# ScalarE turn order for the attention-transpose evacuation, and column layout of the packed QKV/output bias rows in the pipelined pre-LN layer kernel

A Trainium2 kernel in raw Bass, reviewed for correctness before it was run.

## The reference

~~~python
import numpy as np
import jax
import jax.numpy as jnp
def _softmax(x, axis=-1):
    return jax.nn.softmax(x, axis=axis)
def _gelu(x):
    return jax.nn.gelu(x, approximate=True)
def _silu(x):
    return jax.nn.silu(x)
def _sigmoid(x):
    return jax.nn.sigmoid(x)
def _layernorm(x, axis=-1, eps=1e-05):
    m = jnp.mean(x, axis=axis, keepdims=True)
    v = jnp.var(x, axis=axis, keepdims=True)
    return (x - m) / jnp.sqrt(v + eps)
def _scatter_add(tgt, idx, src, axis=0):
    return tgt.at[idx].add(src)
def _segment_sum(src, seg, n):
    return jax.ops.segment_sum(src, seg, n)
kernel_name = 'mk_seq_preln_d1_jaxref_r8_47c918'
def setup_inputs(seed: int=0):
    np.random.seed(seed)
    _w = jnp.asarray
    def _L0_attn_setup():
        import jax, jax.numpy as jnp
        import numpy as np
        import math
        N_HEADS = 16
        def rotate_half(x):
            x1 = x[..., :x.shape[-1] // 2]
            x2 = x[..., x.shape[-1] // 2:]
            return jnp.concatenate([-x2, x1], axis=-1)
        key = jax.random.key(seed)
        ks = jax.random.split(key, 3)
        B, S, D = (2, 256, 256)
        x = jax.random.normal(ks[0], (B, S, D), dtype=jnp.float32)
        w_qkv = jax.random.normal(ks[1], (D, 3 * D), dtype=jnp.float32) * (1.0 / math.sqrt(D))
        b_qkv = jnp.zeros((3 * D,), dtype=jnp.float32)
        w_o = jax.random.normal(ks[2], (D, D), dtype=jnp.float32) * (1.0 / math.sqrt(D))
        b_o = jnp.zeros((D,), dtype=jnp.float32)
        return {'x': x, 'w_qkv': w_qkv, 'b_qkv': b_qkv, 'w_o': w_o, 'b_o': b_o}
    _L0_attn_in = _L0_attn_setup()
    def _L0_ffn_setup():
        import jax, jax.numpy as jnp
        import numpy as np
        B, S, D_IN, D_OUT = (4, 256, 256, 256)
        EPS = 1e-10
        key = jax.random.key(seed)
        kx, kw, kb = jax.random.split(key, 3)
        x = jax.random.normal(kx, (B, S, D_IN), dtype=jnp.float32)
        weight = jax.random.normal(kw, (D_OUT, D_IN), dtype=jnp.float32) * 0.02
        bias = jax.random.normal(kb, (D_OUT,), dtype=jnp.float32) * 0.02
        return {'x': x, 'weight': weight, 'bias': bias}
    _L0_ffn_in = _L0_ffn_setup()
    _d = {'L0_attn_x': _L0_attn_in['x'], 'L0_attn_w_qkv': _L0_attn_in['w_qkv'], 'L0_attn_b_qkv': _L0_attn_in['b_qkv'], 'L0_attn_w_o': _L0_attn_in['w_o'], 'L0_attn_b_o': _L0_attn_in['b_o'], 'L0_ffn_weight': _L0_ffn_in['weight'], 'L0_ffn_bias': _L0_ffn_in['bias']}
    _x0 = _d['L0_attn_x']
    _d['L0_attn_x'] = jax.random.normal(jax.random.fold_in(jax.random.key(seed), 1), (8, 256, 256), dtype=_x0.dtype)
    del _x0
    return _d
def reference(L0_attn_x, L0_attn_w_qkv, L0_attn_b_qkv, L0_attn_w_o, L0_attn_b_o, L0_ffn_weight, L0_ffn_bias):
    def _L0_attn_ref(x, w_qkv, b_qkv, w_o, b_o):
        import jax, jax.numpy as jnp
        import numpy as np
        import math
        N_HEADS = 16
        def rotate_half(x):
            x1 = x[..., :x.shape[-1] // 2]
            x2 = x[..., x.shape[-1] // 2:]
            return jnp.concatenate([-x2, x1], axis=-1)
        B, S, D = x.shape
        H = N_HEADS
        hd = D // H
        qkv = x @ w_qkv + b_qkv
        qkv = qkv.reshape(B, S, H, 3 * hd).transpose(0, 2, 1, 3)
        q, k, v = jnp.split(qkv, 3, axis=-1)
        inv_freq = 1.0 / 10000.0 ** (jnp.arange(0, hd, 2, dtype=jnp.float32) / hd)
        t = jnp.arange(S, dtype=jnp.float32)
        freq = jnp.einsum('s,f->sf', t, inv_freq)
        emb = jnp.concatenate([freq, freq], axis=-1)[None, None]
        sin_cach = jnp.sin(emb)
        cos_cach = jnp.cos(emb)
        cos, sin = (sin_cach, cos_cach)
        q = q * cos + rotate_half(q) * sin
        k = k * cos + rotate_half(k) * sin
        logits = jnp.einsum('bhqd,bhkd->bhqk', q, k) / math.sqrt(hd)
        causal = jnp.tril(jnp.ones((S, S), dtype=bool))[None, None]
        logits = jnp.where(causal, logits, jnp.float32(-9000000000000000.0))
        score = jax.nn.softmax(logits, axis=-1)
        attn = jnp.einsum('bhqk,bhkd->bhqd', score, v)
        attn = attn.transpose(0, 2, 1, 3).reshape(B, S, D)
        return attn @ w_o + b_o
    def _L0_ffn_ref(x, weight, bias):
        import jax, jax.numpy as jnp
        import numpy as np
        B, S, D_IN, D_OUT = (4, 256, 256, 256)
        EPS = 1e-10
        scale = jnp.mean(jnp.abs(weight))
        w_t = jnp.clip(jnp.round(weight / (scale + EPS)), -1.0, 1.0)
        w_ste = weight + jax.lax.stop_gradient(w_t * scale - weight)
        return jnp.einsum('bsi,oi->bso', x, w_ste) + bias
    x = L0_attn_x
    x = x + _L0_attn_ref(_layernorm(x, axis=-1), L0_attn_w_qkv, L0_attn_b_qkv, L0_attn_w_o, L0_attn_b_o)
    x = x + _L0_ffn_ref(_layernorm(x, axis=-1), L0_ffn_weight, L0_ffn_bias)
    return x
_drawn_inputs = setup_inputs
def setup_inputs(seed=0):
    import zlib
    import numpy as np
    out = dict(_drawn_inputs(seed))
    spreads = {'L0_attn_b_qkv': (0.0, 0.1), 'L0_attn_b_o': (0.0, 0.1)}
    factors = {'L0_ffn_bias': 2.938}
    for name, (base, spread) in spreads.items():
        noise = np.random.default_rng([zlib.crc32(name.encode()), seed]).standard_normal(out[name].shape)
        drawn = base * np.exp(spread * noise) if base else spread * noise
        out[name] = jnp.asarray(drawn.astype(out[name].dtype))
    for name, factor in factors.items():
        out[name] = (out[name] * factor).astype(out[name].dtype)
    return out
~~~

## The kernel before

This version deadlocked:

~~~text
DeadlockException: Deadlock detected!
simulate(): machine quiescent with 18 timeline(s) still parked — deadlock:
  core 0 I-1794: parked on DeviceAcquire { device: Engine { engine: PE, component: WAIT_STAGE }, role: OTHER, parts: DeviceParts { mask: 65535, mode: 0 } }
  core 0 I-1794: parked on SemWait { wait: SyncWait { sync_type: semaphore, id: 147, ant_name: Some("exp_done"), wait_mode: sem_ge_reg, wait_value: None, wait_reg: Some("PE_tmp_1791") }, receive_overhead_ns: 29 }
  core 0 I-1795: parked on DeviceAcquire { device: Engine { engine: PE, component: WAIT_STAGE }, role: OTHER, parts: DeviceParts { mask: 65535, mode: 0 } }
  core 0 I-1796: parked on DeviceAcquire { device: Engine { engine: PE, component: WAIT_STAGE }, role: OTHER, parts: DeviceParts { mask: 65535, mode: 0 } }
  core 0 I-1797: parked on DeviceAcquire { device: Engine { engine: PE, component: WAIT_STAGE }, role: OTHER, parts: DeviceParts { mask: 65535, mode: 0 } }
  core 0 I-1799: parked on DeviceAcquire { device: Engine { engine: PE, component: WAIT_STAGE }, role: OTHER, parts: DeviceParts { mask: 65535, mode: 0 } }
  core 0 I-235: parked on SemWait { wait: SyncWait { sync_type: semaphore, id: 132, ant_name: Some("high_made"), wait_mode: sem_ge_reg, wait_value: None, wait_reg: Some("Pool_tmp_218") }, receive_overhead_ns: 35 }
  core 0 I-236: parked on DeviceAcquire { device: Engine { engine: Pool, component: WAIT_STAGE }, role: OTHER, parts: DeviceParts { mask: 65535, mode: 0 } }
[cut]
~~~

~~~python
from contextlib import ExitStack
import numpy as np
import concourse.bass as bass
from concourse import mybir
F32 = mybir.dt.float32
F32R = mybir.dt.float32r
BF16 = mybir.dt.bfloat16
ALU = mybir.AluOpType
ACT = mybir.ActivationFunctionType
AX = mybir.AxisListType
P = 128
B, S, D = 8, 256, 256
H, HD = 16, 16
T = S // P
C = D // P
HALF = HD // 2
QK = 2 * D
ROWS = 64
PROD = 3 * HD
PAIRS = H // 2
G = H // 4
VW = 32
FILLS = 3 * G
EPS = 1e-5
TERNARY_EPS = 1e-10
MASKED = -9e15
TAB_COS, TAB_SIN = 0, HD
TAB = HD + 2 * HD
C_TAB, C_ID, C_MASK, C_SEL, C_END = 0, T * TAB, T * TAB + P, T * TAB + 2 * P, T * TAB + 2 * P + 2
class Seq:
    def __init__(self, c, pair=0):
        self.c, self.pair, self.slot = c, pair, c % 2
    def number(self):
        return self.pair * 2 + self.c
    def count(self, per, n):
        least = per * self.c + n
        if isinstance(self.pair, int):
            return least
        assert least > 0
        return self.pair * (2 * per) + least
    def slot_count(self, per, n):
        least = per * (self.c // 2) + n
        if isinstance(self.pair, int):
            return least
        assert least > 0
        return self.pair * per + least
def wait(eng, sem, value):
    if not isinstance(value, int) or value > 0:
        eng.wait_ge(sem, value)
def wait_apart(eng, sem, value, passed):
    wait(eng, sem, value)
    if not isinstance(value, int):
        eng.sem_inc(passed, 1)
def spread(ap, axis, n):
    ap = ap.unsqueeze(axis)
    shape = list(ap.shape)
    shape[axis] = n
    return ap.to_broadcast(shape)
def layer_kernel(nc, x, w_qkv, b_qkv, w_o, b_o, w_f, b_f, consts, out):
    ctx = ExitStack()
    with ctx:
        def sb(name, shape, dt=F32):
            return ctx.enter_context(nc.sbuf_tensor(name, shape, dt))
        def sem(name):
            return ctx.enter_context(nc.semaphore(name))
        const = sb("const", [P, C_END])
        tab = const[:, C_TAB:C_ID].rearrange("p (t n) -> p t n", t=T)
        ident = const[:, C_ID:C_MASK]
        ident_bf = sb("ident_bf", [P, P], BF16)
        mask_bf = sb("mask_bf", [P, 4, P], BF16)
        wqkv = sb("wqkv", [P, C, 3 * D])
        wqk_h = sb("wqk_h", [P, C, QK], F32R)
        wqk_l = sb("wqk_l", [P, C, QK], F32R)
        wv_h = sb("wv_h", [P, C, D], F32R)
        wv_l = sb("wv_l", [P, C, D], F32R)
        wo = sb("wo", [P, C, D])
        wf = sb("wf", [P, C, D])
        wf_up = sb("wf_up", [P, C, D])
        wf_down = sb("wf_down", [P, C, D])
        wf_t = sb("wf_t", [P, C, D])
        wf_abs = sb("wf_abs", [P, 2])
        wf_scale = sb("wf_scale", [P, 4])
        ones = sb("ones", [P, P])
        bias = sb("bias", [2, 5 * D])
        bias_h = sb("bias_h", [2, 5 * D])
        bias_l = sb("bias_l", [2, 5 * D])
        bias_hr = sb("bias_hr", [2, 5 * D], F32R)
        bias_rows = sb("bias_rows", [2, 5 * D], F32R)
        ones_r = sb("ones_r", [2, P], F32R)
        xs = sb("xs", [P, B, T, D])
        stats = sb("stats", [P, T, 6])
        mean_var = sb("mean_var", [P, T, 2])
        rstd = sb("rstd", [P, 2, T])
        minus_half = sb("minus_half", [P, T])
        xn = sb("xn", [P, T, D])
        xn_h = sb("xn_h", [P, C, S], F32R)
        xn_l = sb("xn_l", [P, C, S], F32R)
        rope_c = sb("rope_c", [P, T, QK])
        rope_s = sb("rope_s", [P, T, QK])
        roped = sb("roped", [P, T, H, 2, HD])
        q_parts = sb("q_parts", [P, T, H, ROWS], F32R)
        k_parts = sb("k_parts", [P, T, H, ROWS], F32R)
        q_t = [sb(f"q_t{i}", [P, PAIRS, S], F32R) for i in range(2)]
        k_t = [sb(f"k_t{i}", [P, PAIRS, S], F32R) for i in range(2)]
        v = [sb(f"v{i}", [P, T, H, VW]) for i in range(2)]
        neg_max = sb("neg_max", [P, T, 2, PAIRS])
        max_parts = sb("max_parts", [P, T, 2, H], F32R)
        max_t = sb("max_t", [2 * H, S])
        probs = [sb(f"probs{i}", [P, FILLS // 2, 512]) for i in range(2)]
        o_t = [sb(f"o_t{i}", [P, 2, 512]) for i in range(2)]
        rsum = sb("rsum", [P, T, H])
        attn = sb("attn", [P, T, H, HD])
        attn_t = sb("attn_t", [P, C, S])
        x2 = sb("x2", [P, T, D])
        stats2 = sb("stats2", [P, T, 6])
        mean_var2 = sb("mean_var2", [P, T, 2])
        rstd2 = sb("rstd2", [P, 2, T])
        xn2 = sb("xn2", [P, T, D])
        xn2_t = sb("xn2_t", [P, C, S])
        y = sb("y", [P, B, T, D])
        def bank(name):
            return ctx.enter_context(nc.psum_tensor(name, [P, 512], F32))
        score_ps = [bank(f"score_ps{i}") for i in range(2)]
        scoret_ps = [bank(f"scoret_ps{i}") for i in range(2)]
        pv_ps = bank("pv_ps")
        a0_ps = bank("a0_ps")
        a1_ps = bank("a1_ps")
        c_ps = bank("c_ps")
        consts_in, wqkv_in, w_in, bias_in = (sem(n) for n in ("consts_in", "wqkv_in", "w_in", "bias_in"))
        x_in = [sem(f"x_in{i}") for i in range(3)]
        memsets = sem("memsets")
        dve_passed, pool_passed = sem("dve_passed"), sem("pool_passed")
        masks_made = sem("masks_made")
        wh_made, wl_made = sem("wh_made"), sem("wl_made")
        bias_h_made, bias_made = sem("bias_h_made"), sem("bias_made")
        wf_step, wf_sum_ps, wf_ready, wft_ps, wft_made = (
            sem(n) for n in ("wf_step", "wf_sum_ps", "wf_ready", "wft_ps", "wft_made"))
        stats_step = sem("stats_step")
        var_made = sem("var_made")
        rstd_step, rstd_made = sem("rstd_step"), sem("rstd_made")
        xn_made = sem("xn_made")
        xnt_ps = sem("xnt_ps")
        xnh_made, xnl_made = sem("xnh_made"), sem("xnl_made")
        qk_ps, v_ps = sem("qk_ps"), sem("v_ps")
        rope_mul = sem("rope_mul")
        rope_made = sem("rope_made")
        high_made, low_made = sem("high_made"), sem("low_made")
        v_made = sem("v_made")
        qkt_ps = sem("qkt_ps")
        qkt_even, qkt_odd = sem("qkt_even"), sem("qkt_odd")
        score_done = sem("score_done")
        max_done = sem("max_done")
        maxh_made, max_split = sem("maxh_made"), sem("max_split")
        maxt_ps, maxt_made = sem("maxt_ps"), sem("maxt_made")
        max_rows = [sem(f"max_rows{i}") for i in range(2)]
        scoret_done = sem("scoret_done")
        exp_done = sem("exp_done")
        causal_done = sem("causal_done")
        pv_done = sem("pv_done")
        o_made = sem("o_made")
        ot_ps = sem("ot_ps")
        rsum_made, attn_made = sem("rsum_made"), sem("attn_made")
        attnt_ps, attnt_made = sem("attnt_ps"), sem("attnt_made")
        proj_ps, x2_made = sem("proj_ps"), sem("x2_made")
        stats2_step, var2_made = sem("stats2_step"), sem("var2_made")
        rstd2_step, rstd2_made = sem("rstd2_step"), sem("rstd2_made")
        xn2_made, xn2t_ps, xn2t_made = sem("xn2_made"), sem("xn2t_ps"), sem("xn2t_made")
        ffn_ps, y_made = sem("ffn_ps"), sem("y_made")
        y_out = sem("y_out")
        LOOPS = (B - 2) // 2
        def turns(eng, turn):
            turn(Seq(0), None, None)
            turn(Seq(1), Seq(0), None)
            with eng.Fori(0, LOOPS) as pair:
                for u in range(2):
                    turn(Seq(2 + u, pair), Seq(1 + u, pair), Seq(u, pair))
            turn(None, Seq(B - 1), Seq(B - 2))
            turn(None, None, Seq(B - 1))
        def score_fill(n):
            r, m = n % 2, n // 2
            return (r, 0, range(4 * m, 4 * m + 4), P) if m < 2 else (r, 1, range(2 * m - 4, 2 * m - 2), S)
        def scoret_fill(n):
            r, octet, m = n % 2, n // (FILLS // 2), n % (FILLS // 2) // 2
            first = 4 * octet
            return r, m % 2, (range(first, first + 2), range(first, first + 4), range(first + 2, first + 4))[m]
        GROUP_FILLS = [range(0, 4), range(4, 6), range(6, 10), range(10, FILLS)]
        block = ctx.enter_context(nc.Block())
        @block.sync
        def _(sp):
            sp.dma_start(xs[:, 0], x[0].rearrange("(t p) d -> p t d", p=P)).then_inc(x_in[0], 16)
            sp.dma_start(const[:], consts).then_inc(consts_in, 16)
            sp.dma_start(wqkv[:], w_qkv.rearrange("(c p) n -> p c n", p=P)).then_inc(wqkv_in, 16)
            for part, b, n in ((0, b_qkv, 3 * D), (3 * D, b_o, D), (4 * D, b_f, D)):
                for r in range(2):
                    sp.dma_start(bias[r:r + 1, part:part + n], b.rearrange("(a n) -> a n", a=1)).then_inc(bias_in, 16)
            sp.dma_start(xs[:, 1], x[1].rearrange("(t p) d -> p t d", p=P)).then_inc(x_in[1], 16)
            sp.dma_start(wo[:], w_o.rearrange("(c p) n -> p c n", p=P)).then_inc(w_in, 16)
            sp.dma_start(wf[:], w_f.rearrange("(c p) n -> p c n", p=P)).then_inc(w_in, 16)
            for n in range(2, B):
                sp.dma_start(xs[:, n], x[n].rearrange("(t p) d -> p t d", p=P)).then_inc(x_in[2], 16)
            def turn(a, b, c):
                if b:
                    wait(sp, maxt_made, b.count(1, 1))
                    for part in range(2):
                        for r in range(2):
                            row = ROWS * r + PROD + part
                            src = part * H + r * PAIRS
                            sp.dma_start(q_t[b.slot][row:row + 1, :, :].bitcast(F32),
                                         max_t[src:src + PAIRS, :]).then_inc(max_rows[b.slot], 16)
                if c:
                    wait(sp, y_made, c.count(1, 1))
                    sp.dma_start(out[c.number()].rearrange("(t p) d -> p t d", p=P),
                                 y[:, c.number()]).then_inc(y_out, 16)
            turns(sp, turn)
            sp.wait_ge(y_out, 16 * B)
        @block.gpsimd
        def _(pool):
            nc.gpsimd.memset(minus_half[:], -0.5).then_inc(memsets, 1)
            nc.gpsimd.memset(ones[:], 1.0).then_inc(memsets, 1)
            nc.gpsimd.memset(ones_r[:].bitcast(F32), 1.0).then_inc(memsets, 1)
            for i in range(2):
                nc.gpsimd.memset(v[i][:, :, :, HD:VW], 1.0).then_inc(memsets, 1)
            nc.gpsimd.memset(q_parts[:, :, :, PROD:ROWS].bitcast(F32), 0.0).then_inc(memsets, 1)
            nc.gpsimd.memset(k_parts[:, :, :, PROD:PROD + 2].bitcast(F32), 1.0).then_inc(memsets, 1)
            nc.gpsimd.memset(k_parts[:, :, :, PROD + 2:ROWS].bitcast(F32), 0.0).then_inc(memsets, 1)
            def inverse_deviation(dst, mv, var_sem, step_sem, made_sem, s):
                wait_apart(pool, var_sem, s.count(1, 1), pool_passed)
                nc.gpsimd.tensor_scalar(dst[:, 0], mv[:, :, 1], 1.0, EPS, ALU.mult, ALU.add).then_inc(step_sem, 1)
                wait(pool, step_sem, s.count(1, 1))
                nc.gpsimd.tensor_tensor(dst[:, 1], dst[:, 0], minus_half[:], ALU.pow).then_inc(made_sem, 1)
            def rope_sum(a, t):
                wait(pool, rope_mul, a.count(2, t + 1))
                wait(pool, low_made, a.count(2, t - 1))
                for half in range(2):
                    dst = roped[:, t, :, :, half * HALF:(half + 1) * HALF].rearrange("p h w i -> p (h w) i")
                    cos = rope_c[:, t, half * D:(half + 1) * D].rearrange("p (n i) -> p n i", i=HALF)
                    sin = rope_s[:, t, half * D:(half + 1) * D].rearrange("p (n i) -> p n i", i=HALF)
                    last = nc.gpsimd.tensor_tensor(dst, cos, sin, ALU.add)
                    if half == 0:
                        last.then_inc(rope_made, 1)
                last.then_inc(rope_made, 1)
            def low_parts(a, t):
                wait(pool, high_made, a.count(2, t + 1))
                nc.gpsimd.tensor_tensor(q_parts[:, t, :, HD:2 * HD], roped[:, t, :, 0, :],
                                        q_parts[:, t, :, 0:HD].bitcast(F32), ALU.subtract)
                nc.gpsimd.tensor_tensor(k_parts[:, t, :, 2 * HD:PROD], roped[:, t, :, 1, :],
                                        k_parts[:, t, :, 0:HD].bitcast(F32), ALU.subtract).then_inc(low_made, 1)
            def causal(b, g):
                for n in GROUP_FILLS[g]:
                    wait_apart(pool, exp_done, b.count(FILLS, n + 1), pool_passed)
                    _, _, pairs = scoret_fill(n)
                    blk = probs[g // 2][:, n % 6, :].rearrange("p (h q) -> p h q", h=len(pairs))[:, :, 0:P]
                    nc.gpsimd.affine_select(out=blk, in_=blk, compare_op=ALU.is_ge, fill=0.0, base=0,
                                            pattern=[[0, blk.shape[1]], [1, P]],
                                            channel_multiplier=-1).then_inc(causal_done, 1)
            def turn(a, b, c):
                if a:
                    inverse_deviation(rstd, mean_var, var_made, rstd_step, rstd_made, a)
                    rope_sum(a, 0)
                    rope_sum(a, 1)
                    low_parts(a, 0)
                    low_parts(a, 1)
                if b:
                    causal(b, 0)
                    causal(b, 1)
                    if not c:
                        causal(b, 2)
                        causal(b, 3)
                if c:
                    inverse_deviation(rstd2, mean_var2, var2_made, rstd2_step, rstd2_made, c)
                if b and c:
                    causal(b, 2)
                    causal(b, 3)
            turns(pool, turn)
        @block.scalar
        def _(act):
            act.wait_ge(wqkv_in, 16)
            for c in range(C):
                w = wqkv[:, c, :].rearrange("p (h w s i) -> p h w s i", h=H, w=3, s=2)
                for s in range(2):
                    dst = wqk_h[:, c, s * D:(s + 1) * D].rearrange("p (h w i) -> p h w i", h=H, w=2)
                    nc.scalar.copy(dst, w[:, :, 0:2, s, :]).then_inc(wh_made, 1)
                nc.scalar.copy(wv_h[:, c, :].rearrange("p (h d) -> p h d", h=H),
                               wqkv[:, c, :].rearrange("p (h n) -> p h n", h=H)[:, :, 2 * HD:]).then_inc(wh_made, 1)
            act.wait_ge(bias_in, 16 * 6)
            nc.scalar.copy(bias_hr[:], bias[:]).then_inc(bias_h_made, 1)
            def max_t_copy(b):
                wait(act, maxt_ps, b.count(1, 1))
                if b.c >= 1 or not isinstance(b.pair, int):
                    before = Seq(b.c - 1, b.pair)
                    wait(act, max_rows[before.slot], before.slot_count(64, 64))
                nc.scalar.copy(max_t[:], a1_ps[0:2 * H, 0:S]).then_inc(maxt_made, 1)
            def high_parts(a, t):
                wait(act, rope_made, a.count(4, 2 * t + 2))
                wait(act, qkt_ps, a.count(8, 0))
                nc.scalar.copy(q_parts[:, t].rearrange("p h (r d) -> p h r d", r=4)[:, :, 0:3:2, :],
                               spread(roped[:, t, :, 0, :], 2, 2))
                nc.scalar.copy(k_parts[:, t, :, 0:2 * HD].rearrange("p h (r d) -> p h r d", r=2),
                               spread(roped[:, t, :, 1, :], 2, 2)).then_inc(high_made, 1)
            def qkt_copy(a, n):
                wait(act, qkt_ps, a.count(8, n + 1))
                dst = (q_t if n < 4 else k_t)[a.slot]
                src = a0_ps if n % 2 == 0 else a1_ps
                nc.scalar.copy(dst[:, 2 * (n % 4):2 * (n % 4) + 2, :].rearrange("p u s -> p (u s)"),
                               src[:]).then_inc(qkt_even if n % 2 == 0 else qkt_odd, 1)
            def exps(b, g):
                wait(act, pv_done, b.count(G, g - g % 2 - 2))
                for n in GROUP_FILLS[g]:
                    wait(act, scoret_done, b.count(FILLS, n + 1))
                    nc.scalar.activation(probs[g // 2][:, n % 6, :], scoret_ps[n % 2][:], ACT.Exp).then_inc(exp_done, 1)
            def turn(a, b, c):
                if b:
                    max_t_copy(b)
                if a:
                    wait(act, xnt_ps, a.count(1, 1))
                    wait(act, v_ps, a.count(1, 0))
                    nc.scalar.copy(xn_h[:].rearrange("p c s -> p (c s)"), a0_ps[:]).then_inc(xnh_made, 1)
                if c:
                    wait(act, attnt_ps, c.count(1, 1))
                    nc.scalar.copy(attn_t[:].rearrange("p c s -> p (c s)"), c_ps[:]).then_inc(attnt_made, 1)
                if a:
                    wait(act, v_ps, a.count(1, 1))
                    wait(act, pv_done, a.count(G, -G))
                    nc.scalar.copy(v[a.slot][:, :, :, 0:HD].rearrange("p t h d -> p (t h) d"),
                                   a1_ps[:].rearrange("p (n d) -> p n d", d=HD)).then_inc(v_made, 1)
                if b:
                    exps(b, 0)
                if a:
                    high_parts(a, 0)
                    high_parts(a, 1)
                if b:
                    exps(b, 1)
                if a:
                    wait(act, scoret_done, a.count(FILLS, -FILLS))
                    for n in (0, 1, 3):
                        qkt_copy(a, n)
                if b:
                    exps(b, 2)
                if a:
                    for n in (4, 6, 7):
                        qkt_copy(a, n)
                if c:
                    wait(act, xn2t_ps, c.count(1, 1))
                    nc.scalar.copy(xn2_t[:].rearrange("p c s -> p (c s)"), c_ps[:]).then_inc(xn2t_made, 1)
                if b:
                    exps(b, 3)
            turns(act, turn)
        @block.vector
        def _(dve):
            def normalise(dst, src, mv, rs, made):
                for t in range(T):
                    last = nc.vector.tensor_scalar(dst[:, t], src[t], mv[:, t, 0:1], rs[:, 1, t:t + 1],
                                                   ALU.subtract, ALU.mult)
                last.then_inc(made, 1)
            def statistics(s, st, mv, src, step, made):
                for t in range(T):
                    nc.vector.bn_stats(st[:, t], src[t]).then_inc(step, 1)
                for t in range(T):
                    wait_apart(dve, step, s.count(T, t + 1), dve_passed)
                    last = nc.vector.bn_aggr(mv[:, t], st[:, t])
                last.then_inc(made, 1)
            def x_tiles(a):
                return [xs[:, a.number(), t, :] for t in range(T)]
            def prepare():
                dve.wait_ge(wqkv_in, 16)
                for c in range(C):
                    w = wqkv[:, c, :].rearrange("p (h w s i) -> p h w s i", h=H, w=3, s=2)
                    for s in range(2):
                        dve.wait_ge(wh_made, 3 * c + s + 1)
                        view = dict(h=H, w=2)
                        nc.vector.tensor_tensor(
                            wqk_l[:, c, s * D:(s + 1) * D].rearrange("p (h w i) -> p h w i", **view),
                            w[:, :, 0:2, s, :],
                            wqk_h[:, c, s * D:(s + 1) * D].bitcast(F32).rearrange("p (h w i) -> p h w i", **view),
                            ALU.subtract).then_inc(wl_made, 1)
                    dve.wait_ge(wh_made, 3 * c + 3)
                    nc.vector.tensor_tensor(
                        wv_l[:, c, :].rearrange("p (h d) -> p h d", h=H),
                        wqkv[:, c, :].rearrange("p (h n) -> p h n", h=H)[:, :, 2 * HD:],
                        wv_h[:, c, :].bitcast(F32).rearrange("p (h d) -> p h d", h=H),
                        ALU.subtract).then_inc(wl_made, 1)
                dve.wait_ge(bias_h_made, 1)
                dve.wait_ge(consts_in, 16)
                nc.vector.tensor_tensor(bias_l[:], bias[:], bias_hr[:].bitcast(F32), ALU.subtract).then_inc(bias_made, 1)
                nc.vector.tensor_scalar(bias_h[:], bias_hr[:].bitcast(F32), const[0:2, C_SEL:C_SEL + 1], None,
                                        ALU.mult).then_inc(bias_made, 1)
                dve.wait_ge(bias_made, 2)
                nc.vector.scalar_tensor_tensor(bias_rows[:], bias_l[:], const[0:2, C_SEL + 1:C_SEL + 2], bias_h[:],
                                               ALU.mult, ALU.add).then_inc(bias_made, 1)
                nc.vector.tensor_copy(ident_bf[:], ident).then_inc(masks_made, 1)
                nc.vector.tensor_copy(mask_bf[:], spread(const[:, C_MASK:C_SEL], 1, 4)).then_inc(masks_made, 1)
            def ternary_sum():
                dve.wait_ge(w_in, 32)
                nc.vector.tensor_reduce(wf_abs[:, 0:1], wf[:], AX.XY, ALU.add,
                                        apply_absolute_value=True).then_inc(wf_step, 1)
            def ternary_weights():
                dve.wait_ge(wf_sum_ps, 1)
                nc.vector.tensor_scalar(wf_scale[:, 0:1], c_ps[:, 0:1], 1.0 / (D * D), None, ALU.mult).then_inc(wf_step, 1)
                dve.wait_ge(wf_step, 2)
                nc.vector.tensor_scalar(wf_scale[:, 1:2], wf_scale[:, 0:1], TERNARY_EPS, 0.5, ALU.add, ALU.mult)
                nc.vector.tensor_scalar(wf_scale[:, 2:3], wf_scale[:, 0:1], TERNARY_EPS, -0.5, ALU.add,
                                        ALU.mult).then_inc(wf_step, 1)
                dve.wait_ge(wf_step, 3)
                nc.vector.tensor_scalar(wf_up[:], wf[:], wf_scale[:, 1:2], wf_scale[:, 0:1], ALU.is_gt, ALU.mult)
                nc.vector.tensor_scalar(wf_down[:], wf[:], wf_scale[:, 2:3], wf_scale[:, 0:1], ALU.is_lt,
                                        ALU.mult).then_inc(wf_step, 1)
                dve.wait_ge(wf_step, 4)
                nc.vector.tensor_tensor(wf_up[:], wf_up[:], wf_down[:], ALU.subtract).then_inc(wf_step, 1)
                dve.wait_ge(wf_step, 5)
                nc.vector.tensor_tensor(wf_down[:], wf_up[:], wf[:], ALU.subtract).then_inc(wf_step, 1)
                dve.wait_ge(wf_step, 6)
                nc.vector.tensor_tensor(wf_up[:], wf[:], wf_down[:], ALU.add).then_inc(wf_ready, 1)
                dve.wait_ge(wft_ps, 1)
                nc.vector.tensor_copy(wf_t[:].rearrange("p c n -> p (c n)"), c_ps[:]).then_inc(wft_made, 1)
            def rope_products(a, t):
                wait(dve, qk_ps, a.count(2, t + 1))
                wait(dve, rope_made, a.count(4, 2 * t - 2))
                src = a1_ps if t == 0 else a0_ps
                n = QK // HD
                nc.vector.tensor_tensor(rope_c[:, t].rearrange("p (n i) -> p n i", i=HD),
                                        src[:].rearrange("p (n i) -> p n i", i=HD),
                                        spread(tab[:, t, TAB_COS:TAB_SIN], 1, n), ALU.mult)
                for half in range(2):
                    other = 1 - half
                    last = nc.vector.tensor_tensor(
                        rope_s[:, t, half * D:(half + 1) * D].rearrange("p (n i) -> p n i", i=HD),
                        src[:, other * D:(other + 1) * D].rearrange("p (n i) -> p n i", i=HD),
                        spread(tab[:, t, TAB_SIN + half * HD:TAB_SIN + (half + 1) * HD], 1, n // 2), ALU.mult)
                last.then_inc(rope_mul, 1)
            def qkt_copy(a, n):
                wait(dve, qkt_ps, a.count(8, n + 1))
                dst = (q_t if n < 4 else k_t)[a.slot]
                src = a0_ps if n % 2 == 0 else a1_ps
                nc.vector.tensor_copy(dst[:, 2 * (n % 4):2 * (n % 4) + 2, :].rearrange("p u s -> p (u s)"),
                                      src[:]).then_inc(qkt_even if n % 2 == 0 else qkt_odd, 1)
            def maxima(a, fills):
                for n in fills:
                    r, t, pairs, keys = score_fill(n)
                    wait(dve, score_done, a.count(FILLS, n + 1))
                    nc.vector.tensor_reduce(neg_max[:, t, r, pairs.start:pairs.stop],
                                            score_ps[r][:].rearrange("p (h k) -> p h k", k=keys),
                                            AX.X, ALU.max, negate=True).then_inc(max_done, 1)
            def split_maxima(b):
                view = neg_max[:].rearrange("p t r u -> p t (r u)")
                dst = max_parts
                wait(dve, max_done, b.count(FILLS, FILLS))
                wait(dve, maxt_ps, b.count(1, 0))
                nc.vector.tensor_copy(dst[:, :, 0], view).then_inc(maxh_made, 1)
                wait(dve, maxh_made, b.count(1, 1))
                nc.vector.tensor_tensor(dst[:, :, 1], view, dst[:, :, 0].bitcast(F32), ALU.subtract).then_inc(max_split, 1)
            def o_copy(b, half):
                wait(dve, pv_done, b.count(G, 2 * half + 2))
                nc.vector.tensor_copy(o_t[b.slot][:, half, :], pv_ps[:]).then_inc(o_made, 1)
            def normalise_attention(c, t):
                wait(dve, ot_ps, c.count(2, t + 1))
                heads = c_ps[:].rearrange("p (h n) -> p h n", h=H)
                nc.vector.reciprocal(rsum[:, t], heads[:, :, HD]).then_inc(rsum_made, 1)
                wait(dve, rsum_made, c.count(2, t + 1))
                nc.vector.tensor_tensor(attn[:, t], heads[:, :, 0:HD], spread(rsum[:, t], 2, HD),
                                        ALU.mult).then_inc(attn_made, 1)
            prepare()
            ternary_sum()
            def turn(a, b, c):
                if b:
                    split_maxima(b)
                if a:
                    if isinstance(a.pair, int):
                        wait(dve, x_in[a.c], 16)
                    else:
                        dve.wait_ge(x_in[2], 16 * (B - 2))
                    statistics(a, stats, mean_var, x_tiles(a), stats_step, var_made)
                if c:
                    normalise_attention(c, 0)
                if a:
                    wait(dve, rstd_made, a.count(1, 1))
                    wait(dve, xnt_ps, a.count(1, 0))
                    normalise(xn, x_tiles(a), mean_var, rstd, xn_made)
                if c:
                    normalise_attention(c, 1)
                if a:
                    wait(dve, xnh_made, a.count(1, 1))
                    wait(dve, v_ps, a.count(1, 0))
                    nc.vector.tensor_tensor(xn_l[:].rearrange("p c s -> p (c s)"), a0_ps[:],
                                            xn_h[:].bitcast(F32).rearrange("p c s -> p (c s)"),
                                            ALU.subtract).then_inc(xnl_made, 1)
                    rope_products(a, 0)
                    rope_products(a, 1)
                if not c and a and not b:
                    ternary_weights()
                if c:
                    wait(dve, proj_ps, c.count(1, 1))
                    nc.vector.tensor_tensor(x2[:].rearrange("p t d -> p (t d)"), c_ps[:],
                                            xs[:, c.number()].rearrange("p t d -> p (t d)"),
                                            ALU.add).then_inc(x2_made, 1)
                    wait(dve, x2_made, c.count(1, 1))
                    statistics(c, stats2, mean_var2, [x2[:, t] for t in range(T)], stats2_step, var2_made)
                if a:
                    qkt_copy(a, 2)
                if b:
                    o_copy(b, 0)
                if a:
                    qkt_copy(a, 5)
                if c:
                    wait(dve, rstd2_made, c.count(1, 1))
                    normalise(xn2, [x2[:, t] for t in range(T)], mean_var2, rstd2, xn2_made)
                if a:
                    maxima(a, range(8))
                if c:
                    wait(dve, ffn_ps, c.count(1, 1))
                    nc.vector.tensor_tensor(y[:, c.number()].rearrange("p t d -> p (t d)"), c_ps[:],
                                            x2[:].rearrange("p t d -> p (t d)"), ALU.add).then_inc(y_made, 1)
                if b:
                    o_copy(b, 1)
                if a:
                    maxima(a, range(8, FILLS))
            turns(dve, turn)
        @block.tensor
        def _(pe):
            mm = nc.tensor.matmul
            def transposed(dst, src, sig, value=1):
                for c in range(C):
                    for t in range(T):
                        last = nc.tensor.transpose(dst[:, c * S + t * P:c * S + (t + 1) * P],
                                                   src[:, t, c * P:(c + 1) * P], ident)
                last.then_inc(sig, value)
            def ternary_scale():
                pe.wait_ge(wf_step, 1)
                pe.wait_ge(memsets, 8)
                mm(c_ps[:, 0:1], ones[:], wf_abs[:, 0:1], start=True, stop=True).then_inc(wf_sum_ps, 1)
            def ternary_transpose():
                pe.wait_ge(wf_ready, 1)
                transposed(c_ps, wf_up, wft_ps)
            def project(a, dst, wh, wl, cols, bias_from, t, sig):
                n = cols.stop - cols.start
                mm(dst[:, cols], ones_r[:], bias_rows[:, bias_from:bias_from + n], start=True, stop=False)
                for c in range(C):
                    toks = slice(t * P, (t + 1) * P)
                    for xpart, wpart in ((xn_h, wh), (xn_h, wl), (xn_l, wh)):
                        last = mm(dst[:, cols], xpart[:, c, toks], wpart[:, c, :], start=False,
                                  stop=c == C - 1 and xpart is xn_l)
                if sig is not None:
                    last.then_inc(sig, 1)
            def qkv(a):
                if isinstance(a.pair, int) and a.c == 0:
                    pe.wait_ge(bias_made, 3)
                    pe.wait_ge(wl_made, 6)
                    pe.wait_ge(memsets, 8)
                wait(pe, xnh_made, a.count(1, 1))
                wait(pe, xnl_made, a.count(1, 1))
                wait(pe, maxt_made, a.count(1, 0))
                wait(pe, qkt_odd, a.count(4, 0))
                project(a, a1_ps, wqk_h, wqk_l, slice(0, QK), 0, 0, qk_ps)
                project(a, a0_ps, wqk_h, wqk_l, slice(0, QK), 0, 1, qk_ps)
                wait(pe, rope_mul, a.count(2, 1))
                project(a, a1_ps, wv_h, wv_l, slice(0, D), QK, 0, None)
                project(a, a1_ps, wv_h, wv_l, slice(D, 2 * D), QK, 1, v_ps)
            def qk_transpose(a, banks):
                for n in banks:
                    if n == 0:
                        wait(pe, low_made, a.count(2, 2))
                        wait(pe, rope_mul, a.count(2, 2))
                    if n == 1:
                        wait(pe, v_made, a.count(1, 1))
                    if n >= 2:
                        wait(pe, qkt_even if n % 2 == 0 else qkt_odd, a.count(4, n // 2))
                    dst = a0_ps if n % 2 == 0 else a1_ps
                    for i in range(2):
                        u = 2 * (n % 4) + i
                        for t in range(T):
                            parts = (q_parts if n < 4 else k_parts)[:, t, 2 * u:2 * u + 2, :]
                            src = parts.bitcast(F32).rearrange("p h n -> p (h n)")
                            last = nc.tensor.transpose(dst[:, i * S + t * P:i * S + (t + 1) * P], src, ident)
                    last.then_inc(qkt_ps, 1)
            def scores(a, fills):
                for n in fills:
                    r, t, pairs, keys = score_fill(n)
                    if n == 0:
                        wait(pe, qkt_even, a.count(4, 4))
                        wait(pe, qkt_odd, a.count(4, 4))
                        if isinstance(a.pair, int) and a.c == 0:
                            pe.wait_ge(masks_made, 2)
                    wait(pe, max_done, a.count(FILLS, n - 1))
                    dst = score_ps[r]
                    diagonal = dst[:].rearrange("p (h k) -> p h k", k=keys)[:, :, keys - P:keys]
                    mm(diagonal, ident_bf[:], mask_bf[:, 0:len(pairs), :], start=True, stop=False,
                       skip_group_check=True)
                    rows = slice(ROWS * r, ROWS * r + PROD)
                    for i, u in enumerate(pairs):
                        last = mm(dst[:, i * keys:(i + 1) * keys], q_t[a.slot][rows, u, t * P:(t + 1) * P],
                                  k_t[a.slot][rows, u, 0:keys], start=False, stop=u == pairs[-1],
                                  skip_group_check=True)
                    last.then_inc(score_done, 1)
            def maxima_transpose(b):
                wait(pe, max_split, b.count(1, 1))
                wait(pe, qkt_odd, b.count(4, 4))
                for t in range(T):
                    last = nc.tensor.transpose(a1_ps[0:2 * H, t * P:(t + 1) * P],
                                               max_parts[:, t].bitcast(F32).rearrange("p w h -> p (w h)"), ident)
                last.then_inc(maxt_ps, 1)
            def scores_t(b, g):
                if g == 0:
                    wait(pe, max_rows[b.slot], b.slot_count(64, 64))
                for n in GROUP_FILLS[g]:
                    wait(pe, exp_done, b.count(FILLS, n - 1))
                    r, t, pairs = scoret_fill(n)
                    width = S - t * P
                    rows = slice(ROWS * r, ROWS * (r + 1))
                    for i, u in enumerate(pairs):
                        last = mm(scoret_ps[r][:, i * width:(i + 1) * width],
                                  k_t[b.slot][rows, u, t * P:(t + 1) * P],
                                  q_t[b.slot][rows, u, t * P:S], start=True, stop=True)
                    last.then_inc(scoret_done, 1)
            def values(b, g):
                wait(pe, causal_done, b.count(FILLS, GROUP_FILLS[g].stop))
                wait(pe, v_made, b.count(1, 1))
                if g % 2 == 0:
                    wait(pe, o_made, b.count(2, g // 2))
                pr, e = probs[g // 2], g % 2
                base = (g % 2) * S
                for t in range(T):
                    for i in range(4):
                        u, r = i // 2, i % 2
                        if t == 0:
                            src = pr[:, 4 * e + r, u * S:(u + 1) * S]
                        else:
                            src = pr[:, 2 + r, (2 * e + u) * P:(2 * e + u + 1) * P]
                        last = mm(pv_ps[VW * i:VW * (i + 1), base + t * P:base + S], v[b.slot][:, t, 4 * g + i, :],
                                  src, start=t == 0, stop=t == 1)
                last.then_inc(pv_done, 1)
            def o_transpose(c):
                wait(pe, o_made, c.count(2, 2))
                for t in range(T):
                    if t == 1:
                        wait(pe, attn_made, c.count(2, 1))
                    for g in range(G):
                        last = nc.tensor.transpose(
                            c_ps[:, g * P:(g + 1) * P],
                            o_t[c.slot][:, g // 2, (g % 2) * S + t * P:(g % 2) * S + (t + 1) * P], ident)
                    last.then_inc(ot_ps, 1)
            def linear(src_t, w, bias_from, sig):
                for t in range(T):
                    cols = slice(t * D, (t + 1) * D)
                    mm(c_ps[:, cols], ones_r[:], bias_rows[:, bias_from:bias_from + D], start=True, stop=False)
                    for c in range(C):
                        last = mm(c_ps[:, cols], src_t[:, c, t * P:(t + 1) * P], w[:, c, :], start=False, stop=c == C - 1)
                last.then_inc(sig, 1)
            pe.wait_ge(consts_in, 16)
            def turn(a, b, c):
                first = a and not b
                if c:
                    o_transpose(c)
                if b:
                    maxima_transpose(b)
                if a:
                    wait(pe, xn_made, a.count(1, 1))
                    wait(pe, qkt_even, a.count(4, 0))
                    transposed(a0_ps, xn, xnt_ps)
                    qkv(a)
                if first:
                    ternary_scale()
                if b:
                    scores_t(b, 0)
                if c:
                    wait(pe, attn_made, c.count(2, 2))
                    transposed(c_ps, attn[:].rearrange("p t h d -> p t (h d)"), attnt_ps)
                if b:
                    scores_t(b, 1)
                    values(b, 0)
                if a:
                    qk_transpose(a, range(0, 4))
                if c:
                    wait(pe, attnt_made, c.count(1, 1))
                    linear(attn_t, wo, 3 * D, proj_ps)
                if b:
                    scores_t(b, 2)
                    values(b, 1)
                if first:
                    ternary_transpose()
                if a:
                    qk_transpose(a, range(4, 8))
                if c:
                    wait(pe, xn2_made, c.count(1, 1))
                    transposed(c_ps, xn2, xn2t_ps)
                if b:
                    scores_t(b, 3)
                if a:
                    scores(a, range(0, 4))
                if b:
                    values(b, 2)
                if a:
                    scores(a, range(4, 8))
                if c:
                    wait(pe, xn2t_made, c.count(1, 1))
                    linear(xn2_t, wf_t, 4 * D, ffn_ps)
                if b:
                    values(b, 3)
                if a:
                    scores(a, range(8, FILLS))
            turns(pe, turn)
def constants():
    inv_freq = (np.float32(1.0) / np.float32(10000.0) ** (np.arange(0, HD, 2, dtype=np.float32) / np.float32(HD)))
    freq = np.arange(S, dtype=np.float32)[:, None] * inv_freq.astype(np.float32)[None, :]
    for_x, for_rotated = np.sin(freq), np.cos(freq)
    scale = np.float32(HD ** -0.5)
    table = np.zeros((P, C_END), np.float32)
    for t in range(T):
        rows = slice(t * P, (t + 1) * P)
        at = C_TAB + t * TAB
        table[:, at:at + HD] = np.concatenate([for_x[rows] * scale, for_x[rows]], 1)
        rotated = np.concatenate([for_rotated[rows] * scale, for_rotated[rows]], 1)
        table[:, at + HD:at + 2 * HD] = -rotated
        table[:, at + 2 * HD:at + 3 * HD] = rotated
    table[:, C_ID:C_MASK] = np.eye(P, dtype=np.float32)
    table[:, C_MASK:C_SEL] = np.where(np.arange(P)[None, :] > np.arange(P)[:, None], np.float32(MASKED), np.float32(0))
    table[0, C_SEL] = 1.0
    table[1, C_SEL + 1] = 1.0
    return table
_INS = ["L0_attn_x", "L0_attn_w_qkv", "L0_attn_b_qkv", "L0_attn_w_o", "L0_attn_b_o", "L0_ffn_weight", "L0_ffn_bias"]
def kernel(**inputs):
    import concourse.bacc as bacc
    from concourse.bass_utils import run_bass_kernel_spmd
    nc = bacc.Bacc("TRN2", target_bir_lowering=False, num_devices=1)
    arrays = {f"in_{name}": np.ascontiguousarray(inputs[name]) for name in _INS}
    arrays["in_consts"] = constants()
    args = [nc.dram_tensor(name, a.shape, mybir.dt.from_np(a.dtype), kind="ExternalInput").ap()
            for name, a in arrays.items()]
    args.append(nc.dram_tensor("out_y", (B, S, D), F32, kind="ExternalOutput").ap())
    layer_kernel(nc, *args)
    r = run_bass_kernel_spmd(nc, [arrays], core_ids=[0])
    return r.results[0]["out_y"]
~~~

## The change

The kernel pipelines eight sequences through three overlapping stages per turn: projection and scores for `a`, softmax and values for `b`, output projection and FFN for `c`. The change moves ScalarE's evacuation of the transposed attention output to after the first group of exponentials, so that ScalarE follows the order in which TensorE produces its inputs. It also builds `bias_rows` in the permuted column order of `wqk_h` and `wv_h`: half, head, q/k, lane for Q and K, then head, lane for V. The high part stays in row 0 and the low part in row 1, and the PE wait on `bias_made` is raised to match.

~~~diff
--- before.py
+++ after.py
@@ -314,18 +314,18 @@
                 if a:
                     wait(act, xnt_ps, a.count(1, 1))
                     wait(act, v_ps, a.count(1, 0))
                     nc.scalar.copy(xn_h[:].rearrange("p c s -> p (c s)"), a0_ps[:]).then_inc(xnh_made, 1)
-                if c:
-                    wait(act, attnt_ps, c.count(1, 1))
-                    nc.scalar.copy(attn_t[:].rearrange("p c s -> p (c s)"), c_ps[:]).then_inc(attnt_made, 1)
                 if a:
                     wait(act, v_ps, a.count(1, 1))
                     wait(act, pv_done, a.count(G, -G))
                     nc.scalar.copy(v[a.slot][:, :, :, 0:HD].rearrange("p t h d -> p (t h) d"),
                                    a1_ps[:].rearrange("p (n d) -> p n d", d=HD)).then_inc(v_made, 1)
                 if b:
                     exps(b, 0)
+                if c:
+                    wait(act, attnt_ps, c.count(1, 1))
+                    nc.scalar.copy(attn_t[:].rearrange("p c s -> p (c s)"), c_ps[:]).then_inc(attnt_made, 1)
                 if a:
                     high_parts(a, 0)
                     high_parts(a, 1)
                 if b:
@@ -384,10 +384,21 @@
                 nc.vector.tensor_tensor(bias_l[:], bias[:], bias_hr[:].bitcast(F32), ALU.subtract).then_inc(bias_made, 1)
                 nc.vector.tensor_scalar(bias_h[:], bias_hr[:].bitcast(F32), const[0:2, C_SEL:C_SEL + 1], None,
                                         ALU.mult).then_inc(bias_made, 1)
                 dve.wait_ge(bias_made, 2)
-                nc.vector.scalar_tensor_tensor(bias_rows[:], bias_l[:], const[0:2, C_SEL + 1:C_SEL + 2], bias_h[:],
-                                               ALU.mult, ALU.add).then_inc(bias_made, 1)
+                nc.vector.tensor_scalar(bias_l[:], bias_l[:], const[0:2, C_SEL + 1:C_SEL + 2], None,
+                                        ALU.mult).then_inc(bias_made, 1)
+                dve.wait_ge(bias_made, 3)
+                high, low = (z[:, 0:3 * D].rearrange("p (h w s i) -> p h w s i", h=H, w=3, s=2)
+                             for z in (bias_h, bias_l))
+                for s in range(2):
+                    nc.vector.tensor_tensor(bias_rows[:, s * D:(s + 1) * D].rearrange("p (h w i) -> p h w i", h=H, w=2),
+                                            high[:, :, 0:2, s, :], low[:, :, 0:2, s, :], ALU.add).then_inc(bias_made, 1)
+                high, low = (z[:, 0:3 * D].rearrange("p (h n) -> p h n", h=H)[:, :, 2 * HD:] for z in (bias_h, bias_l))
+                nc.vector.tensor_tensor(bias_rows[:, QK:QK + D].rearrange("p (h d) -> p h d", h=H), high, low,
+                                        ALU.add).then_inc(bias_made, 1)
+                nc.vector.tensor_tensor(bias_rows[:, 3 * D:], bias_h[:, 3 * D:], bias_l[:, 3 * D:],
+                                        ALU.add).then_inc(bias_made, 1)
                 nc.vector.tensor_copy(ident_bf[:], ident).then_inc(masks_made, 1)
                 nc.vector.tensor_copy(mask_bf[:], spread(const[:, C_MASK:C_SEL], 1, 4)).then_inc(masks_made, 1)
             def ternary_sum():
                 dve.wait_ge(w_in, 32)
@@ -541,9 +552,9 @@
                 if sig is not None:
                     last.then_inc(sig, 1)
             def qkv(a):
                 if isinstance(a.pair, int) and a.c == 0:
-                    pe.wait_ge(bias_made, 3)
+                    pe.wait_ge(bias_made, 7)
                     pe.wait_ge(wl_made, 6)
                     pe.wait_ge(memsets, 8)
                 wait(pe, xnh_made, a.count(1, 1))
                 wait(pe, xnl_made, a.count(1, 1))
~~~

## The check

The check is the build for the chip, then a run in the instruction-level simulator with its race detector on. The run must end, and the outputs must be finite and agree with the reference within bounds. The ways it can end:

A. it passes
B. a data race: two accesses to the same memory (SBUF, PSUM or DRAM) that nothing orders, a PSUM bank conflict among them
C. a semaphore race: a wait that different increments can meet, or an increment or clear that is not ordered with a wait and can change what the wait sees
D. deadlock or hang: instructions wait on each other for ever, whether the build finds the cycle, the simulator stops, or the run times out
E. NaN or inf turns up in an output or on the way
F. wrong values: finite, but they differ from the reference by more than the check allows
G. a read of memory that was never written or still holds another tile's data, or an access out of bounds
H. the build refuses the kernel: no space, an operand or instruction that the hardware rules do not allow, or a check of the builder such as low-precision accumulation
I. the chip stops the program with an error

## The review, before the run

**Cycle behind the earlier hang.** PE issues `scores_t(b, 0)` before the attention transpose that raises `attnt_ps`. Fill n=2 waits for `exp_done` at 12b+1. ScalarE used to wait on `attnt_ps` before `exps(b, 0)`, which closed the loop. ScalarE now runs all four exponentials first, so PE gets through fills 0–3 and reaches the transpose.

**Rest of a full turn.**
- `scores_t(b, 1)` needs `exp_done` of at most 12b+4, which `exps(b, 0)` already gives.
- `values(b, 0)` needs `causal_done` 12b+4. Pool gets there after `low_parts(a, 1)`, which needs `high_parts`. ScalarE runs that right after the `attn_t` copy, and it does not depend on `values`.
- DVE blocks on `proj_ps` before `qkt_copy(a, 2)`. PE transposes 0–3 need only copies 0 and 1, both on ScalarE, so PE reaches `linear`.
- `o_copy(b, 0)` needs `pv_done` 4b+2. PE issues `values(b, 1)` before transposes 4–7. Transpose 7 needs DVE's copy 5, and DVE is free by then.
- `scores_t(b, 2)` needs `exp_done` up to 12b+8. `exps(b, 2)` follows copies 0, 1 and 3, and needs `pv_done` 4b from the previous turn.
- `rstd2` on Pool comes after `causal(b, 1)` and needs only DVE's x2 statistics.
- The two drain turns lose the `a` items and gain no new edge.

**Bias counts.** `bias_made` increments are 2 (subtract, high select), 1 (low select), 2 (Q/K halves), 1 (V) and 1 (b_o, b_f). That makes 7, matching `pe.wait_ge(bias_made, 7)`. The in-place `bias_l` multiply is after wait 2, and the adds are after wait 3.

**Bias layout.** `high[:, :, 0:2, s, :]` is [2,16,2,8], written to 256 columns in `(h w i)` order, the same view as `wqk_h`. V is [2,16,16] at columns 512–767. `bias_rows[:, 3 * D:]` covers 768–1279. All 1280 columns are written, and the shapes match the `wqk_l` subtraction that already built.

**c_ps, shared by five uses per turn.**
- `o_transpose(c)` waits for `o_made` 2c+2. DVE issues that copy after the previous `y`, so the bank is drained.
- The second tile waits for `attn_made` 2c+1; the attention transpose waits for 2c+2.
- The two `linear` calls wait for `attnt_made` and `xn2t_made`; the xn2 transpose waits for `xn2_made`, after DVE read the projection.

**a0_ps and a1_ps.** Each overwrite is behind its reader: `xnh_made`/`xnl_made`, `rope_mul`, `v_made`, `maxt_made`, `qkt_even`/`qkt_odd`. The latter two count from two engines. Each later copy needs a transpose that waited for the earlier count, so the order is fixed.

**Reused SBUF.**
- `probs`: `pv_done` 4b-2 and 4b.
- `v`: `pv_done` 4a-4.
- `max_t`: `max_rows` of the previous sequence.
- `q_t` and `k_t`: two slots, with `scoret_done` 12(a-1) on ScalarE and PE order behind `qkt_ps` on DVE.
- `attn`, `attn_t`, `xn2`, `xn2_t`, `o_t`: in-order engines plus the next stage's semaphore.

`wft_made` has no waiter, but DVE's later `qkt_even` increment covers `wf_t`.

**PSUM bits.** The score mask matmul clears the bank and writes the diagonal. Later matmuls add there and overwrite elsewhere, as the Trainium skill's PSUM page describes for clear bits. `values` opens one group per 32-partition quadrant, and each closes before the next group in its quadrant starts.

**Layout and numerics of stage `c`.** After `o_transpose`, the columns are 16 heads of 32, with sums at column 16. `attn_t` and `wf_t` have input features on partitions. The ternary threshold is strict, agreeing with round-half-to-even at 0.5. `affine_select` zeroes the masked exponentials. The sine/cosine swap of the reference is reproduced in the table.

**Least trust.** Stage `c` deserves it. The hang came in the first turn that has a `c`, so its reads of `c_ps` and its register-indexed `xs` and `y` had little or no run behind them.

Chances: A 0.84, B 0.04, C 0.02, D 0.04, E 0.01, F 0.03, G 0.01, H 0.01, I 0.00.

Forecast: A

## The result

The version passed the check.

## Why

**The moved copy.** The run before and the run after decide this place.

PE's code order in a turn with `b` and `c` is `scores_t(b, 0)`, then `transposed(c_ps, attn[:].rearrange("p t h d -> p t (h d)"), attnt_ps)`. ScalarE's order before the change was `wait(act, attnt_ps, c.count(1, 1))`, then `exps(b, 0)`.

Fills 0 and 1 of `scores_t(b, 0)` wait for `exp_done` at 12b-1 and 12b, which the previous turn supplies. Fill 2 needs 12b+1, the first increment of `exps(b, 0)`. PE therefore waited for ScalarE, and ScalarE waited for a transpose further down PE's code. The tool text fits: PE is parked on `exp_done`, and Pool on `high_made`, which `high_parts` raises after `exps(b, 0)`. ScalarE's own line is not among those printed, so its side comes from the code.

Now all four exponentials run first. Fill 3 needs only 12b+2, so PE reaches the transpose.

**How far the copy could move.** PE runs `wait(pe, attnt_made, c.count(1, 1))` before `scores_t(b, 2)`. A copy placed after `exps(b, 2)` would hang the other way: ScalarE would wait for `scoret_done` at 12b+7, with PE held in front of those matmuls (not run). The chosen place lies between the two limits. DVE's wait on `proj_ps` does not close a loop either, because transposes 0 to 3 need only copies 0 and 1, and both are ScalarE's.

**The bias rows.** Weight columns for Q and K are stored at s·256 + h·16 + w·8 + i. The source bias column is h·48 + w·16 + s·8 + i. The new add reads `high[:, :, 0:2, s, :]` and writes `bias_rows[:, s * D:(s + 1) * D]` through the `(h w i)` view, so both sides agree. V goes from h·48 + 32 + d to 512 + h·16 + d, matching `wv_h`. Columns 768 to 1279 keep their order, as `linear` expects with `3 * D` and `4 * D`.

The earlier code packed all columns in source order beside permuted weights. `b_qkv` is drawn with spread 0.1, so by reading it would have added biases to wrong columns. The hang came before any comparison, and a version with only the reordering in ScalarE is not run.

**The bias count.** DVE raises `bias_made` 2 + 1 + 2 + 1 + 1 = 7 times, and PE has `pe.wait_ge(bias_made, 7)`. Keeping the old value 3 would have left the four adds that fill `bias_rows` outside this wait; PE would then have relied on `xn_made` and `xnl_made`, which DVE raises later in its own order. A value of 8 would have hung the first `qkv` (neither run). `dve.wait_ge(bias_made, 3)` orders the in-place `bias_l` product before the adds.

**`c_ps`.** Each stage-`c` rewrite waits for its reader: `o_made` for the first tile of `o_transpose` (DVE raises it after the previous `y`), `attn_made` for its second tile and for the attention transpose, `attnt_made` and `xn2t_made` for `linear`, `xn2_made` for the next transpose. Moving the ScalarE copy keeps `attnt_made` after the read, so the protection of this bank is unchanged.

**Not settled.** The pass gives no margin on the numbers, and it does not show whether the check would have caught the old bias layout by itself.

## On a chip

A simulator pass does not show that the chip rounds F32R operands as the high/low splits here assume; nothing shown settles that. The Trainium skill's page on ScalarE activation LUTs reports measured `exp` errors up to 165 ULP, so the softmax error on a chip remains to be measured.

## The review in hindsight

The review was right. The deciding step was to set PE's order against ScalarE's and give the wait its number: fill 2 needs `exp_done` at 12b+1. Fill 3 needs 12b+2, so at least the first two exponentials of `exps(b, 0)` must precede the wait on `attnt_ps`; the change puts all four there. It then followed the rest of the turn for a second cycle instead of stopping at the repaired one, and counted `bias_made` to 7 against the changed wait.

One real gap is in the bias part. The review showed that the new layout matches `wqk_h` but did not say that the old one did not. That is the reason for this half of the change: by reading, a value error that the hanging run never reached. It also did not state how late the copy could go: past `exps(b, 2)` it would hang again. The remark that the hang came in the first turn with a `c` follows from the code; the log shows register-valued waits, hence the loop, but no trip.

## What to carry to other kernels

When a wait is moved in one engine's program, list that engine's order and the order of the engine it waits for side by side, and find the earliest and the latest place that close no cycle. A hang stops a run before its values are compared, so read the numerics of a kernel that has deadlocked as if they had never been tested. When weight columns are permuted, check that the bias follows the same index formula; when an operation is split into several, recount the semaphore against every wait on it.
